# A change to a kernel

A Trainium2 kernel in raw Bass. Each change is traced through the code before it is run; then its result is given, and at the end why.

## The inputs

The reference program's inputs, by name, type and shape:

~~~text
x: float32 [2, 1024, 256]
ctx_768: float32 [2, 77, 192]
L0_xattn_ln1_w: float32 [256]
L0_xattn_ln1_b: float32 [256]
L0_xattn_ln2_w: float32 [192]
L0_xattn_ln2_b: float32 [192]
L0_xattn_ln3_w: float32 [256]
L0_xattn_ln3_b: float32 [256]
L0_xattn_Wq: float32 [256, 256]
L0_xattn_Wkv: float32 [192, 512]
L0_xattn_Wproj: float32 [256, 256]
L0_xattn_bproj: float32 [256]
L0_xattn_W1: float32 [256, 1024]
L0_xattn_b1: float32 [1024]
L0_xattn_W2: float32 [1024, 256]
L0_xattn_b2: float32 [256]
L1_xattn_ln1_g: float32 [256]
L1_xattn_ln1_b: float32 [256]
L1_xattn_ln2_g: float32 [256]
L1_xattn_ln2_b: float32 [256]
L1_xattn_ln3_g: float32 [256]
L1_xattn_ln3_b: float32 [256]
L1_xattn_sa_wq: float32 [256, 256]
L1_xattn_sa_bq: float32 [256]
L1_xattn_sa_wk: float32 [256, 256]
L1_xattn_sa_bk: float32 [256]
L1_xattn_sa_wv: float32 [256, 256]
L1_xattn_sa_bv: float32 [256]
L1_xattn_sa_wo: float32 [256, 256]
L1_xattn_sa_bo: float32 [256]
L1_xattn_ca_wq: float32 [256, 256]
L1_xattn_ca_bq: float32 [256]
L1_xattn_ca_wk: float32 [256, 192]
L1_xattn_ca_bk: float32 [256]
L1_xattn_ca_wv: float32 [256, 192]
L1_xattn_ca_bv: float32 [256]
L1_xattn_ca_wo: float32 [256, 256]
L1_xattn_ca_bo: float32 [256]
L1_xattn_mlp_w1: float32 [1024, 256]
L1_xattn_mlp_b1: float32 [1024]
L1_xattn_mlp_w2: float32 [256, 1024]
L1_xattn_mlp_b2: float32 [256]
~~~

## The kernel

This version passes the check below. Parts that the changes do not touch are left out, as marked.

~~~python
from contextlib import ExitStack
import concourse.bass as bass
from concourse import mybir
F32, F32R, BF16 = mybir.dt.float32, mybir.dt.float32r, mybir.dt.bfloat16
ALU, ACT, AX = mybir.AluOpType, mybir.ActivationFunctionType, mybir.AxisListType
P = 128
B, S, D, CTX, L = 2, 1024, 256, 192, 77
HEADS, HD, HID = 16, 16, 1024
T = B * S
NT = T // P
CH = 512
NC = T // CH
TPC = CH // P
CT = D // P
KT = S // P
HB = HID // P
EPS = 1e-5
SCALE = HD ** -0.5
GROUPS = 7
SK = GROUPS * HD
SKM = SK + 3
VW = 32
OW = HD + 1
CREDIT = 64
COLS, ROWS = {}, {}
# ... lines 26 to 30 left out
NCOLS = sum(w for _, w in COLS.values())
for _n in ("l0_bproj", "l0_b2", "sa_bv", "sa_bo", "ca_bo", "l1_b2", "ca_bv"):
    ROWS[_n] = len(ROWS)
WB_Q0, WB_P0, WB_SQ, WB_SK, WB_SV, WB_SO, WB_CQ, WB_CO, WB_W1, WB_W2 = 0, 1, 2, 3, 4, 5, 6, 7, 8, 12
NWB = 16
class Tally:
    def __init__(self, sem, start, total):
        self.sem, self.start, self.total = sem, start, total
    def at(self, n):
        return self.sem, n + self.start
    @property
    def end(self):
        return self.start + self.total
class Stage(dict):
    prev = w = b = None
    two = True
    nout = qk = 0
    def slot(self, c):
        return c % 2 if self.two else 0
    def freed(self, c, ct):
        return 2 * c + ct - (3 if self.two and c > 0 else 1)
def build(nc, x_d, ctx_d, w_d, wm_d, wkv_d, wck_d, wcv_d, cols_d, rows_d, out_d):
    es = ExitStack()
    with es:
        def sb(name, shape, dt):
            return es.enter_context(nc.sbuf_tensor(name, shape, dt))
        def scratch(name, n):
            return nc.dram_tensor(name, [D, 3, n], BF16, kind="Internal").ap()
        q_parts = [scratch("q_parts_l0", T), scratch("q_parts_self", T), scratch("q_parts_cross", T)]
        k_parts = scratch("k_parts_self", T)
        kc_parts = [scratch("kc_parts_l0", B * L), scratch("kc_parts_l1", B * L)]
        X = sb("X", [P, NT, D], F32)
        WH = sb("WH", [P, NWB, 512], F32R)
        WL = sb("WL", [P, NWB, 512], F32R)
        XTH = sb("XTH", [P, 2, CT, CH], F32R)
        XTL = sb("XTL", [P, 2, CT, CH], F32R)
        XN = sb("XN", [P, 2, TPC, D], F32)
        SCR = sb("SCR", [P, 6144], F32)
        STK = sb("STK", [P, 8, T], BF16)
        V = sb("V", [P, NT, D], F32)
        VS = sb("VS", [P, 2, B, KT, VW], F32)
        OU = sb("OU", [P, NT, HEADS, OW], F32)
        KSC = sb("KSC", [P, 2, HEADS, B * L], BF16)
        VC = sb("VC", [L, 2, B, D], F32)
        colv = sb("colv", [P, NCOLS], F32)
        rowv = sb("rowv", [P, len(ROWS), D], F32)
        identf = sb("identf", [P, P], F32)
        identb = sb("identb", [P, P], BF16)
        bst = sb("bst", [P, NT, 6], F32)
        mv = sb("mv", [P, NT, 2], F32)
        var_eps = sb("var_eps", [P, NT], F32)
        rstd = sb("rstd", [P, NT], F32)
        half = sb("half", [P, NT], F32)
        unused = sb("unused", [P, 2], F32)
        rsum = sb("rsum", [P, 2, TPC * HEADS], F32)
        nmax = sb("nmax", [P, 2, NT], F32)
        nres = sb("nres", [P, 2, NT], F32)
        nparts = sb("nparts", [P, 2, 3 * NT], BF16)
        nrow = sb("nrow", [3 * NT, 2, P], BF16)
        PS = es.enter_context(nc.psum_tensor("PS", [P, 8, 512], F32))
        XF = SCR[:, 0:2048].rearrange("p (a c n) -> p a c n", a=2, c=CT)
        RES = SCR[:, 2048:3072].rearrange("p (r n) -> p r n", r=2)
        QP = SCR[:, 3072:6144].bitcast(BF16).rearrange("p (s t n) -> p s t n", s=4, t=3)
        GF = SCR[:, 2048:3072].rearrange("p (r n) -> p r n", r=2)
        PT = SCR[:, 0:4096].rearrange("p (s n) -> p s n", s=2)
        OS = SCR[:, 4096:5120].rearrange("p (s n) -> p s n", s=2)
        RAW = STK[:, :, :].rearrange("p s n -> p (s n)").bitcast(F32).rearrange("p (b n) -> p b n", b=NWB)
        Vf = V[:, :, :].rearrange("p t c -> p (t c)")
        RAW2 = Vf.rearrange("p (b n) -> p b n", b=8)
        WCA = RAW[:, 8:10, :]
        WCB = RAW[0:CTX - P, 10:12, :]
        OUf = OU[:, :, :, :].rearrange("p t h w -> p (t h w)")
        CX = OUf[0:L, 0:384].rearrange("p (b c) -> p b c", b=B)
        CN = OUf[0:L, 384:768].rearrange("p (b c) -> p b c", b=B)
        YT = OUf[:, 768:768 + 4 * B * L].rearrange("p (k n) -> p k n", k=4)
        KR = OUf[:, 1408:1408 + 4 * B * L].rearrange("p (k n) -> p k n", k=4)
        KP = OUf[:, 2048:2048 + 6 * B * L].bitcast(BF16).rearrange("p (k t n) -> p k t n", k=4, t=3)
        def whl(w, blk, ct, off, n):
            return w[:, blk, ct * D + off:ct * D + off + n]
        def w1(w, ct, h):
            f = ct * HID + h * P
            return w[:, WB_W1 + f // 512, f % 512:f % 512 + P]
        def w2(w, h):
            f = h * D
            return w[:, WB_W2 + f // 512, f % 512:f % 512 + D]
        def col(name, i):
            return colv[:, COLS[name][0] + i:COLS[name][0] + i + 1]
        def row(name):
            return rowv[:, ROWS[name], :]
        sems, starts = {}, {}
        def stage(**totals):
            out = Stage()
            for name, total in totals.items():
                if name not in sems:
                    sems[name] = es.enter_context(nc.semaphore(name))
                    starts[name] = CREDIT
                out[name] = Tally(sems[name], starts[name], total)
                starts[name] += total
            return out
        ld = {n: es.enter_context(nc.semaphore("ld_" + n)) for n in ("x0", "x1", "x2", "x3", "ctx", "wq", "w", "wc", "cols", "rows", "mlp0", "mlp1")}
        s_const = es.enter_context(nc.semaphore("s_const"))
        s_const2 = es.enter_context(nc.semaphore("s_const2"))
        s_ones = es.enter_context(nc.semaphore("s_ones"))
        s_credit = es.enter_context(nc.semaphore("s_credit"))
        s_passed = es.enter_context(nc.semaphore("s_passed"))
        s_out = es.enter_context(nc.semaphore("s_out"))
        def front(nout, qk, prev=None, w=None, b=None):
            t = dict(bn=NT, bn2=NT if qk else 0, var=NC if qk else 0, rs=NC if qk else 0, xn=NT,
                     xn_pool=0 if qk else NT, tr=NC * CT, xf=NC * CT, xh=NC * CT, xl=NC * CT if qk else 0,
                     mm=nout * NC, ev=nout * NC)
            if qk:
                t |= dict(part1=qk * NC, part2=qk * NC, part3=qk * NC)
                t |= {f"stored{s}": 16 * qk * NC // 4 for s in range(4)}
            else:
                t |= dict(xb=NT)
            st = stage(**t)
            st.nout, st.qk, st.prev, st.w, st.b = nout, qk, prev, w, b
            return st
        def mlp(prev, w, b):
            st = stage(bn=NT, bn2=NT, var=NC, rs=NC, xn=NT, tr=NC * CT, xf=NC * CT, xh=NC * CT, xl=NC * CT,
                       m1=HB * NC, gelu=HB * NC, gh=HB * NC, gl=HB * NC, m2=(HB - 1) * NC, ev=NT, acc=NT, xb=NT)
            st.two, st.prev, st.w, st.b = False, prev, w, b
            return st
        def attention(keys_steps, loads, groups):
            n = HEADS
            ways = 4 if keys_steps == 1 else 2
            stacks = {f"stack{k}": loads * n // ways for k in range(ways)}
            return stage(**stacks, smax=groups * n, maxed=groups * n,
                         msplit=5 * n, mtr=n, mrow=n, mdma0=8 * n, mdma1=8 * n,
                         st=4 * keys_steps * n, exped=4 * keys_steps * n, vs=n, pv=4 * keys_steps * n,
                         os=n, otr=n, ou=n)
        cx = stage(c_bn=2, c_bn2=2, c_var=1, c_rs=1, c_n=2, c_tr=4, c_yt=4, c_mm=8, c_p1=4, c_r=4, c_p2=4, c_p3=4,
                   c_v=4, c_store=16 * 4, c_stack=16 * 14)
        split0 = stage(w_high=NWB, w_low=NWB)
        A0 = front(2, 2, None, "l0_ln1_w", "l0_ln1_b")
        C0 = attention(1, 32, 2)
        P0 = front(4, 0)
        M0 = mlp(P0, "l0_ln3_w", "l0_ln3_b")
        A1 = front(8, 4, M0, "l1_ln1_w", "l1_ln1_b")
        ones_set = stage(ones_rows=32)
        C1 = attention(KT, 80, NT)
        P1 = front(4, 0)
        A2 = front(2, 2, P1, "l1_ln2_w", "l1_ln2_b")
        split1 = stage(w_high=8, w_low=8)
        C2 = attention(1, 32, 2)
        P2 = front(4, 0)
        M1 = mlp(P2, "l1_ln3_w", "l1_ln3_b")
        def join(eng, st, names):
            for name in names.split():
                eng.wait_ge(st[name].sem, st[name].end)
        ALL_C = "stack0 stack1 smax maxed msplit mtr mrow mdma0 mdma1 st exped vs pv os otr ou"
        def pe_transposes(pe, st, c):
            s = st.slot(c)
            pe.wait_ge(*st["xn"].at(4 * c + 4))
            if st.w is None:
                pe.wait_ge(*st["xn_pool"].at(4 * c + 4))
            for ct in range(CT):
                pe.wait_ge(*st["xf"].at(st.freed(c, ct)))
                for t in range(TPC):
                    last = nc.tensor.transpose(PS[:, 2 * s + ct, t * P:(t + 1) * P],
                                               XN[:, s, t, ct * P:(ct + 1) * P], identf[:])
                last.then_inc(st["tr"].sem, 1)
        def split_mm(out, pairs):
            n = len(pairs)
            for k, (lh, ll, rh, rl) in enumerate(pairs):
                nc.tensor.matmul(out, lh, rh, start=(k == 0), stop=False)
                nc.tensor.matmul(out, ll, rh, start=False, stop=False)
                last = nc.tensor.matmul(out, lh, rl, start=False, stop=(k == n - 1))
            return last
        def pe_front(pe, st, tform, tokform, nxt=None):
            outs = [(blk, m, None) for blk, m in tform] + [(blk, None, t) for blk in tokform for t in range(TPC)]
            for c in range(NC):
                a = c % 2
                pe.wait_ge(*st["xl" if st.w else "xf"].at(2 * c + 2))
                for o, (blk, m, t) in enumerate(outs):
                    k = len(outs) * c + o
                    pe.wait_ge(*st["ev"].at(k - 3))
                    if m is not None:
                        out = PS[:, 4 + k % 4, :]
                        pairs = [(whl(WH, blk, ct, m * P, P), whl(WL, blk, ct, m * P, P),
                                  XTH[:, a, ct, :], XTL[:, a, ct, :]) for ct in range(CT)]
                    else:
                        out = PS[:, 4 + k % 4, 0:D]
                        pairs = [(XTH[:, a, ct, t * P:(t + 1) * P], XTL[:, a, ct, t * P:(t + 1) * P],
                                  whl(WH, blk, ct, 0, D), whl(WL, blk, ct, 0, D)) for ct in range(CT)]
                    split_mm(out, pairs).then_inc(st["mm"].sem, 1)
                    if o == len(outs) // 2 - 1:
                        if c < NC - 2:
                            pe_transposes(pe, st, c + 2)
                        elif nxt and c == NC - 1:
                            pe_transposes(pe, nxt, 0)
            if nxt and nxt.two:
                pe_transposes(pe, nxt, 1)
        def pe_mlp(pe, st, nxt=None):
            def m1(c, h):
                pe.wait_ge(*st["gelu"].at(8 * c + h - 1))
                split_mm(PS[:, 2 + h % 2, :], [(w1(WH, ct, h), w1(WL, ct, h), XTH[:, 0, ct, :], XTL[:, 0, ct, :])
                                               for ct in range(CT)]).then_inc(st["m1"].sem, 1)
            def m2(c, h):
                pe.wait_ge(*st["gh"].at(8 * c + h + 1))
                for t in range(TPC):
                    if h == 0:
                        pe.wait_ge(*st["ev"].at(4 * c + t - 3))
                    g = XTH[:, 1, h % 2, t * P:(t + 1) * P]
                    nc.tensor.matmul(PS[:, 4 + t, 0:D], g, w2(WH, h), start=(h == 0), stop=False)
                    nc.tensor.matmul(PS[:, 4 + t, 0:D], g, w2(WL, h), start=False, stop=False)
                pe.wait_ge(*st["gl"].at(8 * c + h + 1))
                for t in range(TPC):
                    mm = nc.tensor.matmul(PS[:, 4 + t, 0:D], XTL[:, 1, h % 2, t * P:(t + 1) * P], w2(WH, h),
                                          start=False, stop=(h == HB - 1))
                    if h == HB - 1:
                        mm.then_inc(st["acc"].sem, 1)
                    elif t == TPC - 1:
                        mm.then_inc(st["m2"].sem, 1)
            def chunk(c, last):
                pe.wait_ge(*st["xl"].at(2 * c + 2))
                m1(c, 0)
                for h in range(1, HB):
                    m1(c, h)
                    if h < HB - 1:
                        m2(c, h - 1)
                if not last:
                    pe_transposes(pe, st, c + 1)
                elif nxt:
                    pe_transposes(pe, nxt, 0)
                m2(c, HB - 2)
                m2(c, HB - 1)
            for c in range(NC):
                chunk(c, c == NC - 1)
            if nxt:
                join(pe, st, "gelu")
                pe_transposes(pe, nxt, 1)
        def pe_mrow(pe, st, h, par, out):
            pe.wait_ge(*st["msplit"].at(5 * h + 5))
            pe.wait_ge(*st["mrow"].at(h))
            pe.wait_ge(*st["ou"].at(out))
            pe.sem_inc(s_passed, 1)
            nc.tensor.transpose(PS[0:3 * NT, 7, 0:P // 2].bitcast(BF16), nparts[:, par, :], identb[:]
                                ).then_inc(st["mtr"].sem, 1)
        def pe_ot(pe, st, h, par):
            pe.wait_ge(*st["os"].at(h + 1))
            pe.wait_ge(*st["ou"].at(h))
            for i in range(TPC):
                last = nc.tensor.transpose(PS[:, 7, i * P:(i + 1) * P], OS[:, par, i * P:(i + 1) * P], identf[:])
            last.then_inc(st["otr"].sem, 1)
        def pe_cross(pe, st, layer):
            def smax(h, par, g):
                if g == 0:
                    pe.wait_ge(*st[f"stack{h % 4}"].at(32 * (h // 4) + 32))
                pe.wait_ge(*st["maxed"].at(2 * h + g - 1))
                for i in range(8):
                    tile = 8 * g + i
                    b = g
                    last = nc.tensor.matmul(PS[:, 2 * g + i // 4, (i % 4) * P:(i % 4) * P + L],
                                            STK[0:SK, h % 8, tile * P:(tile + 1) * P],
                                            KSC[0:SK, layer, h, b * L:(b + 1) * L], start=True, stop=True)
                last.then_inc(st["smax"].sem, 1)
            def score(h, par, j):
                if j == 0:
                    pe.wait_ge(*st[f"mdma{par}"].at(16 * half_of(h, par) + 16))
                pe.wait_ge(*st["exped"].at(4 * h + j - 1))
                b = j // 2
                nc.tensor.matmul(PS[0:L, 4 + j % 2, :], KSC[0:SKM, layer, h, b * L:(b + 1) * L],
                                 STK[0:SKM, h % 8, j * CH:(j + 1) * CH], start=True, stop=True
                                 ).then_inc(st["st"].sem, 1)
            def values(h, par, j):
                if j == 0:
                    pe.wait_ge(*st["vs"].at(h + 1))
                    pe.wait_ge(*st["os"].at(h))
                pe.wait_ge(*st["exped"].at(4 * h + j + 1))
                nc.tensor.matmul(PS[32 * j:32 * j + VW, 6, :], VS[0:L, par, j // 2, 0, :],
                                 PT[0:L, par, j * CH:(j + 1) * CH], start=True, stop=True
                                 ).then_inc(st["pv"].sem, 1)
# ... lines 304 to 318 left out
        def heads_until(n):
            return min(n, HEADS) if isinstance(n, int) else n
        def half_of(h, par):
            return (h - par) // 2
        def pipeline(unit, first=0, last=HEADS + 8):
            for u in range(first, last):
                unit(u, u % 2, lambda k, u=u: 0 <= u - k < HEADS)
        def self_lag(s, lag):
            g = s - lag
            return -(g // KT), g % KT
        def pipeline_self(eng, unit):
            for u in range(2):
                unit(u, u % 4, lambda k, u=u: 0 <= u - k < HEADS)
            with eng.Fori(0, 3) as i:
                for k in range(2, 6):
                    unit(4 * i + k, k % 4, lambda k: True)
            for u in range(14, HEADS + 3):
                unit(u, u % 4, lambda k, u=u: 0 <= u - k < HEADS)
        def score_banks(drain):
            return (4, 5, 0, 1) if drain else (4, 5, 4, 5)
        SELF_STEP = [(dict(m="max", s="score", v="values")[w[0]], int(w[1]))
                     for w in "m0 s0 m1 s1 v0 v1 v2 v3 s2 m2 s3 m3".split()]
        def pe_self(pe, st):
            def smax(h, m, i, n):
                if i == 0 and n == 0:
                    pe.wait_ge(*st[f"stack{m % 2}"].at(80 * half_of(h, m % 2) + 80))
                if n == 0:
                    pe.wait_ge(*st["maxed"].at(16 * h + i - 1))
                b = i // KT
                mm = nc.tensor.matmul(PS[:, 2 * (i % 2) + n, :], STK[0:SK, m, i * P:(i + 1) * P],
                                      STK[0:SK, m + 4, b * S + n * CH:b * S + (n + 1) * CH],
                                      start=True, stop=True)
                if n == 1:
                    mm.then_inc(st["smax"].sem, 1)
            def score(h, m, kt, j, drain, first):
                if kt == 0 and j == 0:
                    pe.wait_ge(*st[f"mdma{m % 2}"].at(16 * half_of(h, m % 2) + 16))
                banks = score_banks(drain)
                if drain and kt == 4 and j == 2:
                    join(pe, st, "maxed")
                pe.wait_ge(*st["exped"].at(32 * h + 4 * kt + j + 1 - (2 if first else len(set(banks)))))
                b = j // 2
                nc.tensor.matmul(PS[:, banks[j], :], STK[0:SKM, m + 4, b * S + kt * P:b * S + (kt + 1) * P],
                                 STK[0:SKM, m, j * CH:(j + 1) * CH], start=True, stop=True
                                 ).then_inc(st["st"].sem, 1)
            def values(h, par, kt, j):
                if kt == 0 and j == 0:
                    pe.wait_ge(*st["vs"].at(h + 1))
                    pe.wait_ge(*st["os"].at(h))
                pe.wait_ge(*st["exped"].at(32 * h + 4 * kt + j + 1))
                nc.tensor.matmul(PS[32 * j:32 * j + VW, 6, :], VS[:, par, j // 2, kt, :],
                                 PT[:, kt % 2, j * CH:(j + 1) * CH], start=(kt == 0), stop=(kt == KT - 1)
                                 ).then_inc(st["pv"].sem, 1)
# ... lines 372 to 390 left out
        def act_high(act, st, c):
            for ct in range(CT):
                act.wait_ge(*st["tr"].at(2 * c + ct + 1))
                act.wait_ge(*st["mm"].at(max(st.nout * (c - 1), 0)))
                nc.scalar.copy(XTH[:, c % 2, ct, :], PS[:, 2 * (c % 2) + ct, :]).then_inc(st["xh"].sem, 1)
        def act_xf(act, st, c):
            s = st.slot(c)
            for ct in range(CT):
                act.wait_ge(*st["tr"].at(2 * c + ct + 1))
                act.wait_ge(*st["xl"].at(st.freed(c, ct)))
                nc.scalar.activation(XF[:, s, ct, :], PS[:, 2 * s + ct, :], ACT.Identity,
                                     scale=col(st.w, ct), bias=col(st.b, ct)).then_inc(st["xf"].sem, 1)
        def act_part2(act, st, k):
            act.wait_ge(*st["ev"].at(st.nout * (k // st.qk) + k % st.qk + 1))
            nc.scalar.copy(QP[:, k % 4, 1, :], RES[:, k % 2, :]).then_inc(st["part2"].sem, 1)
        def act_xh(act, st, c):
            for ct in range(CT):
                act.wait_ge(*st["xf"].at(2 * c + ct + 1))
                if c > 1:
                    act.wait_ge(*st["mm"].at(st.nout * (c - 1)))
                elif st is A1:
                    join(act, M0, "acc" if c else "m1")
                elif st is A2:
                    act.wait_ge(*P1["mm"].at(16 if c else 12))
                nc.scalar.copy(XTH[:, c % 2, ct, :], XF[:, c % 2, ct, :]).then_inc(st["xh"].sem, 1)
        def act_front(act, st, biases, nxt=None, after={}):
            for c in range(NC):
                for o, (name, m) in enumerate(biases):
                    k = st.qk * c + o
                    act.wait_ge(*st["mm"].at(st.nout * c + o + 1))
                    act.wait_ge(*st[f"stored{k % 4}"].at(16 * (k // 4)))
                    nc.scalar.activation(QP[:, k % 4, 0, :], PS[:, 4 + (st.nout * c + o) % 4, :], ACT.Identity,
                                         bias=col(name, m)).then_inc(st["part1"].sem, 1)
                    if o > 0:
                        act_part2(act, st, k - 1)
                    if o == st.nout // 2 - 1 and c < NC - 2:
                        act_xf(act, st, c + 2)
                    if o == st.qk - 1:
                        act_part2(act, st, k)
                if biases and c < NC - 2:
                    act_xh(act, st, c + 2)
                if c in after:
                    after[c]()
                if not biases:
                    if c < NC - 2:
                        act_high(act, st, c + 2)
                    elif c == NC - 1:
                        if not nxt.two:
                            nc.scalar.activation(unused[:, 1:2], half[:, 0:1], ACT.Gelu)
                        join(act, st, "xf")
                        act_xf(act, nxt, 0)
                        if nxt.two:
                            act_xh(act, nxt, 0)
                            act_xf(act, nxt, 1)
                            act_xh(act, nxt, 1)
        def act_mlp(act, st, b1, nxt=None):
            def chunk(c, last):
                for h in range(HB):
                    act.wait_ge(*st["m1"].at(8 * c + h + 1))
                    act.wait_ge(*st["gl"].at(8 * c + h - 1))
                    nc.scalar.activation(GF[:, h % 2, :], PS[:, 2 + h % 2, :], ACT.Gelu, bias=col(b1, h)
                                         ).then_inc(st["gelu"].sem, 1)
                if not last:
                    act_xf(act, st, c + 1)
                elif nxt:
                    act_xf(act, nxt, 0)
                    act_xh(act, nxt, 0)
# ... lines 458 to 462 left out
        def out_view(h):
            return OU[:, :, h, :].rearrange("p (j i) w -> p j i w", i=TPC)
        BACK = PS[:, 7, :].rearrange("p (i j w) -> p j i w", i=TPC, j=4)[:, :, :, 0:OW]
        def act_cross(act, st):
            def unit(u, par, on):
                if on(7):
                    act.wait_ge(*st["otr"].at(u - 6))
                    nc.scalar.copy(out_view(u - 7), BACK).then_inc(st["ou"].sem, 1)
                if on(4):
                    h = u - 4
                    for j in range(4):
                        act.wait_ge(*st["st"].at(4 * h + j + 1))
                        act.wait_ge(*st["pv"].at(4 * h + j - 7))
                        nc.scalar.activation(PT[0:L, par, j * CH:(j + 1) * CH], PS[0:L, 4 + j % 2, :], ACT.Exp,
                                             scale=SCALE).then_inc(st["exped"].sem, 1)
# ... lines 478 to 499 left out
        def dve_stats(dve, st, c):
            s0 = 4 * c
            if st is A0:
                dve.wait_ge(ld[f"x{c}"], 16)
            else:
                dve.wait_ge(*st.prev["ev"].at(4 * c + 4))
            for t in range(TPC):
                nc.vector.bn_stats(bst[:, s0 + t, :], X[:, 4 * c + t, :]).then_inc(st["bn"].sem, 1)
            for t in range(TPC):
                dve.wait_ge(*st["bn"].at(4 * c + t + 1))
                dve.sem_inc(s_passed, 1)
                nc.vector.bn_aggr(mv[:, s0 + t, :], bst[:, s0 + t, :]).then_inc(st["bn2"].sem, 1)
        def divided(c, t):
            return (XN[:, c % 2, t, :].rearrange("p (h d) -> p h d", h=HEADS), OU[:, 4 * c + t, :, 0:HD],
                    rsum[:, c % 2, t * HEADS:(t + 1) * HEADS].rearrange("p (h o) -> p h o", o=1)
                    .to_broadcast([P, HEADS, HD]))
# ... lines 516 to 530 left out
        def dve_xl(dve, st, c):
            s = st.slot(c)
            for ct in range(CT):
                dve.wait_ge(*st["xh"].at(2 * c + ct + 1))
                if st.w:
                    nc.vector.tensor_tensor(XTL[:, s, ct, :], XF[:, s, ct, :], XTH[:, s, ct, :].bitcast(F32),
                                            ALU.subtract).then_inc(st["xl"].sem, 1)
                else:
                    nc.vector.tensor_tensor(XTL[:, s, ct, :], PS[:, 2 * s + ct, :], XTH[:, s, ct, :].bitcast(F32),
                                            ALU.subtract).then_inc(st["xf"].sem, 1)
        def stats_ahead(st, nxt, c):
            if c == NC - 2:
                return (0, 1) if nxt.two else (0,)
            return (2,) if nxt.two else ()
# ... lines 545 to 607 left out
        def dve_mrow(dve, st, h, par):
            dve.wait_ge(*st["mtr"].at(h + 1))
            dve.wait_ge(*st[f"mdma{par}"].at(16 * half_of(h, par)))
            nc.vector.tensor_copy(nrow[:, par, :], PS[0:3 * NT, 7, 0:P // 2].bitcast(BF16)
                                  ).then_inc(st["mrow"].sem, 1)
# ... lines 613 to 631 left out
            def unit(u, m, on):
                par = m % 2
                for s in range(KT):
                    if s == 2 and on(1):
                        dve_mrow(dve, st, u - 1, 1 - par)
                    if on(0):
                        for i in (2 * s, 2 * s + 1):
                            dve.wait_ge(*st["smax"].at(16 * u + i + 1))
                            if i == 0:
                                dve.wait_ge(*st["msplit"].at(5 * (u - 1)))
                            nc.vector.tensor_reduce(nmax[:, par, i:i + 1], PS[:, 2 * (i % 2):2 * (i % 2) + 2, :],
                                                    AX.XY, ALU.max, negate=True).then_inc(st["maxed"].sem, 1)
            pipeline_self(dve, unit)
        def pool_copy(out, in_):
            return nc.gpsimd.tensor_scalar(out, in_, 1.0, 0.0, ALU.mult, ALU.add)
        def pool_rstd(pool, st, c):
            at = slice(4 * c, 4 * c + 4)
            pool.wait_ge(*st["bn2"].at(4 * c + 4))
            pool.sem_inc(s_passed, 1)
            nc.gpsimd.tensor_scalar(var_eps[:, at], mv[:, at, 1], EPS, 1.0, ALU.add, ALU.mult
                                    ).then_inc(st["var"].sem, 1)
            pool.wait_ge(*st["var"].at(c + 1))
            pool.sem_inc(s_passed, 1)
            nc.gpsimd.tensor_tensor(rstd[:, at], var_eps[:, at], half[:, at], ALU.pow).then_inc(st["rs"].sem, 1)
        def pool_xh(pool, st, c):
            for ct in range(CT):
                pool.wait_ge(*st["xf"].at(2 * c + ct + 1))
                pool.sem_inc(s_passed, 1)
                if c == 0:
                    pool.wait_ge(*st.prev["mm"].at(12))
                else:
                    pool.wait_ge(*st["m1"].at(8 * c))
                pool_copy(XTH[:, 0, ct, :], XF[:, 0, ct, :]).then_inc(st["xh"].sem, 1)
        def pool_divide(pool, st, c):
            pool.wait_ge(*st["bn"].at(4 * c + 4))
            pool.wait_ge(*st["tr"].at(2 * c - 2 if c else 0))
            for t in range(TPC // 2, TPC):
                nc.gpsimd.tensor_tensor(*divided(c, t), ALU.mult).then_inc(st["xn_pool"].sem, 2)
# ... lines 670 to 713 left out
            for c in range(NC):
                chunk(c, c == NC - 1)
        def pool_msplit(pool, st, h, par, ngroups):
            pool.wait_ge(*st["maxed"].at(ngroups * (h + 1)))
            pool.sem_inc(s_passed, 1)
            pool.wait_ge(*st["mtr"].at(h - 1))
            pool.sem_inc(s_passed, 1)
            src = nmax
            for k in range(3):
                part = nparts[:, par, NT * k:NT * (k + 1)]
                pool_copy(part, src[:, par, :]).then_inc(st["msplit"].sem, 1)
                pool.wait_ge(*st["msplit"].at(5 * h + 2 * k + 1))
                pool.sem_inc(s_passed, 1)
                if k < 2:
                    nc.gpsimd.tensor_tensor(nres[:, par, :], src[:, par, :], part, ALU.subtract
                                            ).then_inc(st["msplit"].sem, 1)
                    pool.wait_ge(*st["msplit"].at(5 * h + 2 * k + 2))
                    pool.sem_inc(s_passed, 1)
                    src = nres
        def pool_bias(st, bias, tiles):
            for t in tiles:
                nc.gpsimd.tensor_tensor(X[:, t, :], X[:, t, :], row(bias), ALU.add).then_inc(st["xb"].sem, 1)
        def pool_cross(pool, st, layer, Pj, bias):
            def unit(u, par, on):
                if on(4):
                    h = u - 4
                    pool.wait_ge(*st["pv"].at(4 * (h - 1)))
                    pool.sem_inc(s_passed, 1)
                    nc.gpsimd.tensor_copy(VS[0:L, par, :, 0, 0:HD], VC[:, layer, :, bass.ds(h * HD, HD)]
                                          ).then_inc(st["vs"].sem, 1)
                if on(0):
                    pool_msplit(pool, st, u, par, 2)
                if HEADS <= u < HEADS + 4:
                    pool_bias(Pj, bias, range(4 * (u - HEADS), 4 * (u - HEADS) + 4))
            pipeline(unit)
        def pool_self(pool, st):
            Vv = V[:, :, :].rearrange("p (b k) c -> p b k c", b=B)
            def unit(u, m, on):
                par = m % 2
                if on(1):
                    h = u - 1
                    pool.wait_ge(*st["pv"].at(32 * (h - 1)))
                    pool.sem_inc(s_passed, 1)
                    nc.gpsimd.tensor_copy(VS[:, 1 - par, :, :, 0:HD], Vv[:, :, :, bass.ds(h * HD, HD)]
                                          ).then_inc(st["vs"].sem, 1)
                if on(0):
                    pool_msplit(pool, st, u, par, NT)
            pipeline_self(pool, unit)
        def sp_store_parts(sp, st, dests, ks):
            for k in ks:
                c = k // st.qk
                dst, m = dests[k % st.qk]
                sp.wait_ge(*st["part3"].at(k + 1))
                sp.dma_start(dst[m * P:(m + 1) * P, :, c * CH:(c + 1) * CH], QP[:, k % 4, :, :]
                             ).then_inc(st[f"stored{k % 4}"].sem, 16)
        def load_q(sp, st, way, h, slot, src):
            parts = src[bass.ds(h * HD, HD), :, :].rearrange("(g d) t n -> g (d t) n", g=1)
            sp.dma_start(STK[0:96, slot, :], parts.to_broadcast([2, 48, T])).then_inc(st[f"stack{way}"].sem, 16)
            sp.dma_start(STK[96:SK, slot, :], src[bass.ds(h * HD, HD), 0, :]).then_inc(st[f"stack{way}"].sem, 16)
        def load_k(sp, st, way, h, slot, src):
            for g in range(2):
                sp.dma_start(STK[48 * g:48 * g + 48, slot, :], src[bass.ds(h * HD, HD), g:g + 1, :]
                             .to_broadcast([HD, 3, T])).then_inc(st[f"stack{way}"].sem, 16)
            sp.dma_start(STK[96:SK, slot, :], src[bass.ds(h * HD, HD), 2, :]).then_inc(st[f"stack{way}"].sem, 16)
        def store_mrow(sp, st, h, par, slot):
            sp.wait_ge(*st["mrow"].at(h + 1))
            sp.dma_start(STK[SK:SKM, slot, :],
                         nrow[:, par, :]
                         ).then_inc(st[f"mdma{par}"].sem, 16)
        def sp_cross(sp, st, src, A, stores):
            def load(h, par):
                sp.wait_ge(*st["st"].at(4 * (h - 7)))
                sp.wait_ge(*st[f"stack{h % 4}"].at(32 * (h // 4)))
                load_q(sp, st, h % 4, h, h % 8, src)
            def unit(u, par, on):
                if on(2):
                    store_mrow(sp, st, u - 2, par, (u - 2) % 8)
                if u == 4:
                    join(sp, A, "stored1 stored3")
                if on(-4):
                    load(u + 4, par)
            load(0, 0)
            stores()
            for h in range(1, 4):
                load(h, h % 2)
            pipeline(unit, last=HEADS + 2)
        def sp_self(sp, st, stores):
            def load(h, m):
                par = m % 2
                sp.wait_ge(*st["st"].at(32 * (h - 3)))
                sp.wait_ge(*st[f"stack{par}"].at(80 * half_of(h, par)))
                load_q(sp, st, par, h, m, q_parts[1])
                load_k(sp, st, par, h, m + 4, k_parts)
            def unit(u, m, on):
                if on(1):
                    store_mrow(sp, st, u - 1, (m + 1) % 2, (m - 1) % 4)
                if on(-2):
                    load(u + 2, (m + 2) % 4)
            load(0, 0)
            stores()
            load(1, 1)
            join(sp, A1, "stored2 stored3")
            pipeline_self(sp, unit)
        block = es.enter_context(nc.Block())
        qk0 = [("zero", 0), ("zero", 1)]
        qk1 = [("sa_bq", 0), ("sa_bk", 0), ("sa_bq", 1), ("sa_bk", 1)]
        qk2 = [("ca_bq", 0), ("ca_bq", 1)]
        @block.sync
        def _(sp):
            for counting in sems.values():
                sp.sem_inc(counting, CREDIT)
            def load_x(c):
                b, h = c // 2, c % 2
                sp.dma_start(X[:, 4 * c:4 * c + 4, :], x_d[b, h * CH:(h + 1) * CH, :].rearrange("(t p) c -> p t c", p=P)
                             ).then_inc(ld[f"x{c}"], 16)
            sp.dma_start(colv[:], cols_d).then_inc(ld["cols"], 16)
            sp.dma_start(CX[:], ctx_d.rearrange("b t c -> t b c")).then_inc(ld["ctx"], 16)
            load_x(0)
            sp.dma_start(RAW[:, 0:2, :], w_d[:, 0:2, :]).then_inc(ld["wq"], 16)
            load_x(1)
            sp.dma_start(WCA[:, 0, :], wkv_d[0:P, :]).then_inc(ld["wc"], 16)
            sp.dma_start(WCB[:, 0, :], wkv_d[P:CTX, :]).then_inc(ld["wc"], 16)
            for i, w in enumerate((wck_d, wcv_d)):
                sp.dma_start(WCA[:, 1, i * D:(i + 1) * D], w[0:P, :]).then_inc(ld["wc"], 16)
                sp.dma_start(WCB[:, 1, i * D:(i + 1) * D], w[P:CTX, :]).then_inc(ld["wc"], 16)
            load_x(2)
            load_x(3)
            sp.dma_start(rowv[:], rows_d.rearrange("(o r) c -> o r c", o=1).to_broadcast([P, len(ROWS), D])
                         ).then_inc(ld["rows"], 16)
            sp.dma_start(RAW[:, 2:8, :], w_d[:, 2:8, :]).then_inc(ld["w"], 16)
            q_dests = [(q_parts[0], 0), (q_parts[0], 1)]
            sp_store_parts(sp, A0, q_dests, range(2))
            def store_context(layer):
                for i in (2 * layer, 2 * layer + 1):
                    sp.wait_ge(*cx["c_p3"].at(i + 1))
                    sp.dma_start(kc_parts[layer][(i % 2) * P:(i % 2 + 1) * P, :, :],
                                 KP[:, i, :, :]).then_inc(cx["c_store"].sem, 16)
            def stack_context(layer):
                sp.wait_ge(*cx["c_store"].at(32 * layer + 32))
                for g in range(GROUPS):
                    rows = slice(48 * (g // 3) + g % 3, 48 * (g // 3) + 48, 3) if g < 6 else slice(96, SK)
                    sp.dma_start(KSC[rows, layer, :, :],
                                 kc_parts[layer][:, g // 3, :].rearrange("(h d) n -> d h n", d=HD)
                                 ).then_inc(cx["c_stack"].sem, 16)
            sp.dma_start(RAW2, w_d[:, 8:NWB, :]).then_inc(ld["mlp0"], 16)
            sp_store_parts(sp, A0, q_dests, range(2, 4))
            store_context(0)
            sp.wait_ge(s_ones, 1)
            stack_context(0)
            store_context(1)
            sp_store_parts(sp, A0, q_dests, range(4, 7))
            join(sp, A0, "stored0 stored2")
            sp.wait_ge(*split0["w_low"].at(8))
            join(sp, cx, "c_mm")
            sp_cross(sp, C0, q_parts[0], A0, lambda: sp_store_parts(sp, A0, q_dests, range(7, 8)))
            stack_context(1)
            join(sp, C0, "st")
            ones = KSC[SK:SKM, :, :, :].rearrange("p l h n -> p (l h n)")[:, 0:2 * T].rearrange("p (s n) -> p s n", s=2)
            for k in range(2):
                sp.dma_start(STK[SK:SKM, 4 + 2 * k:6 + 2 * k, :], ones).then_inc(ones_set["ones_rows"].sem, 16)
            qk_dests = [(q_parts[1], 0), (k_parts, 0), (q_parts[1], 1), (k_parts, 1)]
            sp_store_parts(sp, A1, qk_dests, range(14))
            join(sp, A1, "stored0 stored1")
            join(sp, C0, "smax st")
            join(sp, ones_set, "ones_rows")
            sp_self(sp, C1, lambda: sp_store_parts(sp, A1, qk_dests, range(14, 16)))
            join(sp, C1, "vs")
            sp.dma_start(RAW2, wm_d).then_inc(ld["mlp1"], 16)
            qc_dests = [(q_parts[2], 0), (q_parts[2], 1)]
            sp_store_parts(sp, A2, qc_dests, range(7))
            join(sp, A2, "stored0 stored2")
            join(sp, C1, "st")
            sp_cross(sp, C2, q_parts[2], A2, lambda: sp_store_parts(sp, A2, qc_dests, range(7, 8)))
            for c in range(NC):
                sp.wait_ge(*M1["ev"].at(4 * c + 4))
                b, h = c // 2, c % 2
                sp.dma_start(out_d[b, h * CH:(h + 1) * CH, :].rearrange("(t p) c -> p t c", p=P),
                             X[:, 4 * c:4 * c + 4, :]).then_inc(s_out, 16)
            sp.wait_ge(s_out, 16 * NC)
        @block.tensor
        def _(pe):
            pe.wait_ge(s_const, 3)
            pe.wait_ge(ld["ctx"], 16)
            for layer in (1, 0):
                src = CX if layer else CN
                if layer == 0:
                    pe.wait_ge(*cx["c_n"].at(2))
                for k, (c0, cn) in enumerate(((0, P), (P, CTX - P))):
                    for b in range(B):
                        last = nc.tensor.transpose(PS[0:cn, 4 + 2 * layer + k, b * L:(b + 1) * L],
                                                   src[:, b, c0:c0 + cn], identf[0:L, 0:L])
                    last.then_inc(cx["c_tr"].sem, 1)
            pe_transposes(pe, A0, 0)
            pe.wait_ge(ld["wc"], 96)
            pe.wait_ge(*cx["c_yt"].at(4))
            for i in range(4):
                layer, m = i // 2, i % 2
                nc.tensor.matmul(PS[:, 4 + i, 0:B * L], WCA[:, layer, m * P:(m + 1) * P], YT[:, 2 * layer, :],
                                 start=True, stop=False)
                nc.tensor.matmul(PS[:, 4 + i, 0:B * L], WCB[:, layer, m * P:(m + 1) * P],
                                 YT[0:CTX - P, 2 * layer + 1, :], start=False, stop=True
                                 ).then_inc(cx["c_mm"].sem, 1)
            pe_transposes(pe, A0, 1)
            for i in range(4):
                layer, b = i // 2, i % 2
                pe.wait_ge(*cx["c_r"].at(i + 1))
                nc.tensor.matmul(PS[0:L, 4 + i, 0:D], YT[:, 2 * layer, b * L:(b + 1) * L], WCA[:, layer, D:2 * D],
                                 start=True, stop=False)
                nc.tensor.matmul(PS[0:L, 4 + i, 0:D], YT[0:CTX - P, 2 * layer + 1, b * L:(b + 1) * L],
                                 WCB[:, layer, D:2 * D], start=False, stop=True).then_inc(cx["c_mm"].sem, 1)
            join(pe, cx, "c_v")
            pe.wait_ge(*split0["w_low"].at(2))
            pe_front(pe, A0, [(WB_Q0, 0), (WB_Q0, 1)], [])
            join(pe, A0, "xf ev")
            pe.wait_ge(*cx["c_stack"].at(16 * GROUPS))
            pe.wait_ge(s_const2, 2)
            pe.wait_ge(s_ones, 2)
            def project(C, Pj, blk, nxt):
                join(pe, C, "maxed exped os ou")
                pe_transposes(pe, Pj, 0)
                pe_transposes(pe, Pj, 1)
                pe_front(pe, Pj, [], [blk], nxt)
            pe_cross(pe, C0, 0)
            pe.wait_ge(*split0["w_low"].at(8))
            project(C0, P0, WB_P0, M0)
            join(pe, split0, "w_low")
            pe_mlp(pe, M0, A1)
            pe_front(pe, A1, [(WB_SQ, 0), (WB_SK, 0), (WB_SQ, 1), (WB_SK, 1)], [WB_SV])
            join(pe, A1, "xf ev")
            pe_self(pe, C1)
            project(C1, P1, WB_SO, A2)
            pe_front(pe, A2, [(WB_CQ, 0), (WB_CQ, 1)], [])
            join(pe, A2, "xf ev")
            join(pe, cx, "c_stack")
            pe_cross(pe, C2, 1)
            project(C2, P2, WB_CO, M1)
            join(pe, split1, "w_low")
            pe_mlp(pe, M1)
        @block.scalar
        def _(act):
            act.wait_ge(ld["cols"], 16)
            def high(blk):
                nc.scalar.copy(WH[:, blk, :], RAW[:, blk, :]).then_inc(split0["w_high"].sem, 1)
            for layer in (1, 0):
                for k, cn in enumerate((P, CTX - P)):
                    i = 2 * layer + k
                    act.wait_ge(*cx["c_tr"].at((3 if layer == 0 else 1) + k))
                    if layer:
                        y = nc.scalar.copy(YT[0:cn, i, :], PS[0:cn, 4 + i, 0:B * L])
                    else:
                        y = nc.scalar.activation(YT[0:cn, i, :], PS[0:cn, 4 + i, 0:B * L], ACT.Identity,
                                                 scale=col("l0_ln2_w", k)[0:cn], bias=col("l0_ln2_b", k)[0:cn])
                    y.then_inc(cx["c_yt"].sem, 1)
            act.wait_ge(ld["wq"], 16)
            high(0)
            high(1)
            act_xf(act, A0, 0)
            act_xh(act, A0, 0)
            for i in range(4):
                act.wait_ge(*cx["c_mm"].at(i + 1))
                nc.scalar.activation(KP[:, i, 0, :], PS[:, 4 + i, 0:B * L], ACT.Identity,
                                     bias=col("ca_bk" if i > 1 else "zero", i % 2)).then_inc(cx["c_p1"].sem, 1)
            act_xf(act, A0, 1)
            act_xh(act, A0, 1)
            def act_mlp_weights(split, loaded):
                act.wait_ge(loaded, 16)
                for k in range(8):
                    nc.scalar.copy(WH[:, WB_W1 + k, :], RAW2[:, k, :]).then_inc(split["w_high"].sem, 1)
            def highs():
                act.wait_ge(ld["w"], 16)
                for blk in range(2, 8):
                    high(blk)
            act_front(act, A0, qk0, None, {0: highs})
            act_mlp_weights(split0, ld["mlp0"])
            join(act, A0, "xl part3 stored0 stored1 stored2 stored3")
            join(act, cx, "c_store")
            def project(C, Pj, nxt):
                join(act, C, "pv otr")
                act_high(act, Pj, 0)
                act_high(act, Pj, 1)
                act_front(act, Pj, [], nxt)
            act_cross(act, C0)
            project(C0, P0, M0)
            act_mlp(act, M0, "l0_b1", A1)
            act_front(act, A1, qk1)
            join(act, A1, "xl part3 stored0 stored1 stored2 stored3")
            join(act, P0, "xn xn_pool")
            act_self(act, C1)
            project(C1, P1, A2)
            act_front(act, A2, qk2)
            join(act, M0, "acc")
            act_mlp_weights(split1, ld["mlp1"])
            join(act, A2, "xl part3 stored0 stored1 stored2 stored3")
            join(act, P1, "xn xn_pool")
            act_cross(act, C2)
            project(C2, P2, M1)
            act_mlp(act, M1, "l1_b1")
        @block.vector
        def _(dve):
            nc.vector.memset(KSC[96:P, :, :, :], 1.0).then_inc(s_ones, 1)
            dve.wait_ge(ld["ctx"], 16)
            for b in range(B):
                nc.vector.bn_stats(bst[0:L, b, :], CX[:, b, :]).then_inc(cx["c_bn"].sem, 1)
            for b in range(B):
                dve.wait_ge(*cx["c_bn"].at(b + 1))
                nc.vector.bn_aggr(mv[0:L, b, :], bst[0:L, b, :]).then_inc(cx["c_bn2"].sem, 1)
            dve.wait_ge(*cx["c_rs"].at(1))
            for b in range(B):
                nc.vector.tensor_scalar(CN[:, b, :], CX[:, b, :], mv[0:L, b, 0:1], rstd[0:L, b:b + 1],
                                        ALU.subtract, ALU.mult).then_inc(cx["c_n"].sem, 1)
            dve.wait_ge(s_const, 4)
            nc.vector.tensor_copy(identb[:], identf[:]).then_inc(s_ones, 1)
            def low(blk):
                dve.wait_ge(*split0["w_high"].at(blk + 1))
                nc.vector.tensor_tensor(WL[:, blk, :], RAW[:, blk, :], WH[:, blk, :].bitcast(F32), ALU.subtract
                                        ).then_inc(split0["w_low"].sem, 1)
            dve_stats(dve, A0, 0)
            dve_norm(dve, A0, 0)
            dve_stats(dve, A0, 1)
            dve_norm(dve, A0, 1)
            dve_stats(dve, A0, 2)
            low(0)
            low(1)
            dve.wait_ge(ld["cols"], 16)
            for i in range(4):
                dve.wait_ge(*cx["c_p1"].at(i + 1))
                nc.vector.scalar_tensor_tensor(KR[:, i, :], PS[:, 4 + i, 0:B * L],
                                               col("ca_bk" if i > 1 else "zero", i % 2), KP[:, i, 0, :],
                                               ALU.add, ALU.subtract).then_inc(cx["c_r"].sem, 1)
            dve_xl(dve, A0, 0)
            dve.wait_ge(ld["rows"], 16)
            for i in range(4):
                dve.wait_ge(*cx["c_mm"].at(5 + i))
                if i < 2:
                    v = nc.vector.tensor_copy(VC[:, 0, i, :], PS[0:L, 4 + i, 0:D])
                else:
                    v = nc.vector.tensor_tensor(VC[:, 1, i - 2, :], PS[0:L, 4 + i, 0:D], row("ca_bv")[0:L], ALU.add)
                v.then_inc(cx["c_v"].sem, 1)
            def context_parts():
                for i in range(4):
                    dve.wait_ge(*cx["c_r"].at(i + 1))
                    nc.vector.tensor_copy(KP[:, i, 1, :], KR[:, i, :]).then_inc(cx["c_p2"].sem, 1)
                for i in range(4):
                    dve.wait_ge(*cx["c_p2"].at(i + 1))
                    nc.vector.tensor_tensor(KP[:, i, 2, :], KR[:, i, :], KP[:, i, 1, :], ALU.subtract
                                            ).then_inc(cx["c_p3"].sem, 1)
            def lows(blocks):
                for blk in blocks:
                    low(blk)
            dve_front(dve, A0, qk0, None, None, {0: context_parts, 1: lambda: lows(range(2, 5)),
                                                 2: lambda: lows(range(5, 8))})
            def dve_mlp_weights(split, before):
                for k in range(8):
                    dve.wait_ge(*split["w_high"].at(before + k + 1))
                    nc.vector.tensor_tensor(WL[:, WB_W1 + k, :], RAW2[:, k, :], WH[:, WB_W1 + k, :].bitcast(F32),
                                            ALU.subtract).then_inc(split["w_low"].sem, 1)
            dve_mlp_weights(split0, 8)
            join(dve, A0, "part3 stored0 stored1 stored2 stored3")
            def project(C, Pj, nxt):
                join(dve, C, "ou")
                for c in range(2):
                    dve_norm(dve, Pj, c)
                dve_xl(dve, Pj, 0)
                dve_front(dve, Pj, [], "x", nxt)
            dve_cross(dve, C0)
            project(C0, P0, M0)
            dve_mlp(dve, M0, A1)
            dve_front(dve, A1, qk1, "v")
            dve_self(dve, C1)
            project(C1, P1, A2)
            dve_front(dve, A2, qk2, None)
            dve_mlp_weights(split1, 0)
            join(dve, A2, "part3 stored0 stored1 stored2 stored3")
            dve_cross(dve, C2)
            project(C2, P2, M1)
            dve_mlp(dve, M1)
        @block.gpsimd
        def _(pool):
            nc.gpsimd.memset(identf[:], 0.0).then_inc(s_const, 1)
            nc.gpsimd.memset(half[:], -0.5).then_inc(s_const, 1)
            pool.wait_ge(s_const, 1)
            nc.gpsimd.affine_select(out=identf[:], in_=identf[:], compare_op=ALU.not_equal, fill=1.0, base=0,
                                    pattern=[[-1, P]], channel_multiplier=1).then_inc(s_const, 2)
            nc.gpsimd.memset(VS[:], 0.0).then_inc(s_const2, 1)
            pool.wait_ge(s_const2, 1)
            nc.gpsimd.memset(VS[:, :, :, :, HD:HD + 1], 1.0).then_inc(s_const2, 1)
            pool.wait_ge(*cx["c_bn2"].at(2))
            nc.gpsimd.tensor_scalar(var_eps[0:L, 0:2], mv[0:L, 0:2, 1], EPS, 1.0, ALU.add, ALU.mult
                                    ).then_inc(cx["c_var"].sem, 1)
            join(pool, cx, "c_var")
            pool.wait_ge(s_const, 4)
            nc.gpsimd.tensor_tensor(rstd[0:L, 0:2], var_eps[0:L, 0:2], half[0:L, 0:2], ALU.pow
                                    ).then_inc(cx["c_rs"].sem, 1)
            join(pool, cx, "c_n")
            pool_rstd(pool, A0, 0)
            pool_rstd(pool, A0, 1)
            pool_rstd(pool, A0, 2)
            pool_front(pool, A0)
            pool.wait_ge(s_const2, 2)
            pool.wait_ge(ld["rows"], 16)
            join(pool, cx, "c_v")
            def project(Pj, nxt):
                pool_divide(pool, Pj, 0)
                pool_divide(pool, Pj, 1)
                pool_front(pool, Pj, nxt)
            join(pool, A0, "xn")
            pool_cross(pool, C0, 0, P0, "l0_bproj")
            project(P0, M0)
# ... lines 1122 to 1133 left out
def kernel(**inputs):
# ... lines 1135 to 1139 left out
    def square(w):
        k, n = w.shape
        return w.reshape(k // P, P, n).transpose(1, 0, 2).reshape(P, -1, 512)
# ... lines 1143 to 1153 left out
    for name, (at, width) in COLS.items():
# ... lines 1155 to 1165 left out
    args = [nc.dram_tensor(k, v.shape, mybir.dt.from_np(v.dtype), kind="ExternalInput").ap()
            for k, v in arrays.items()]
    out = nc.dram_tensor("out", (B, S, D), F32, kind="ExternalOutput").ap()
# ... lines 1169 to 1172 left out
~~~

## The check

Each version is built for the chip and then run in the instruction-level simulator with its race detector on. The run must end, and the outputs must be finite and agree with the reference within bounds. A version can fail by a data race, a semaphore race, a deadlock, NaN or inf, wrong values, a read of memory that it has not written, or a refusal by the build. The simulator fills memory that was never written with NaN and refuses most reads of bytes that still belong to an earlier tile. The race detector takes semaphore waits and drains, with what follows from them, as order. Queue order serves between TensorE's matmuls and transposes, except in the row-tile case below; on another engine it does not order a compute instruction's write after an earlier compute instruction's read, whatever the distance. It also counts as data races, when nothing orders them, two engines on one PSUM bank and 32-partition quadrant, reads included; two matmuls from different row tiles of one tiling mode into one bank and quadrant; and two Pool instructions in which different Q7 cores both read or both write the same 16 partitions, the cores being counted from each operand's start partition. A wait on an engine's compute instruction covers its earlier compute instructions. Most reads of SBUF or PSUM bytes last written under another tensor's name are refused, padding included.

## Change 1, to the kernel above

~~~diff
--- before.py
+++ after.py
@@ -841,6 +841,7 @@
             sp.dma_start(rowv[:], rows_d.rearrange("(o r) c -> o r c", o=1).to_broadcast([P, len(ROWS), D])
                          ).then_inc(ld["rows"], 16)
             sp.dma_start(RAW[:, 2:8, :], w_d[:, 2:8, :]).then_inc(ld["w"], 16)
+            sp.dma_start(RAW2, w_d[:, 8:NWB, :]).then_inc(ld["mlp0"], 16)
             q_dests = [(q_parts[0], 0), (q_parts[0], 1)]
             sp_store_parts(sp, A0, q_dests, range(2))
             def store_context(layer):
@@ -855,13 +856,11 @@
                     sp.dma_start(KSC[rows, layer, :, :],
                                  kc_parts[layer][:, g // 3, :].rearrange("(h d) n -> d h n", d=HD)
                                  ).then_inc(cx["c_stack"].sem, 16)
-            sp.dma_start(RAW2, w_d[:, 8:NWB, :]).then_inc(ld["mlp0"], 16)
-            sp_store_parts(sp, A0, q_dests, range(2, 4))
             store_context(0)
+            store_context(1)
             sp.wait_ge(s_ones, 1)
             stack_context(0)
-            store_context(1)
-            sp_store_parts(sp, A0, q_dests, range(4, 7))
+            sp_store_parts(sp, A0, q_dests, range(2, 7))
             join(sp, A0, "stored0 stored2")
             sp.wait_ge(*split0["w_low"].at(8))
             join(sp, cx, "c_mm")
~~~

### Trace

1. Hunks in order.
 - Hunk 1 puts `sp.dma_start(RAW2, w_d[:, 8:NWB, :])` (V bytes, semaphore `ld["mlp0"]`) ahead of the stores of parts 0 and 1.
 - Hunk 2a removes that load from its old place, and removes `sp_store_parts(..., range(2, 4))` ahead of `store_context(0)`.
 - Hunk 2b puts `store_context(1)` directly after `store_context(0)`, before `sp.wait_ge(s_ones, 1)` and `stack_context(0)`. It touches KP slots 2 and 3, kc_parts[1] and `c_store`.
 - Hunk 2c merges the part stores into `range(2, 7)` after `stack_context(0)`.

2. RAW2 load. RAW2 is V viewed as 8 blocks of 512: 16*256 = 4096 floats per partition, the same as 8*512. The old place had only the `part3` waits of parts 0 and 1 in front of it. Does anything touch V before that? The printed prologue uses RAW (on STK), CX and YT (on OU) and VC, none of them V. The first printed readers are `act_mlp_weights(split0, ld["mlp0"])`, which waits for 16, and `dve_mlp_weights`, which waits on `w_high`. One DMA increments `mlp0`, so 16 means complete. No conflict here.

3. Waits delayed for parts 2 and 3. Could holding these stores back lock the front? ACT waits `stored{k % 4}` at 16*(k//4).
 - k = 0..3 wait for 0 more.
 - k = 4 needs stored0 at 16 and k = 5 needs stored1 at 16, both from `range(2)`, still issued early.
 - k = 6 needs stored2 at 16 and k = 7 needs stored3 at 16, which come from the merged loop.
 SP must therefore get through the context section without needing part 6 or 7.

4. What the context section needs: `c_p3` at 1, 2, 3, 4, `s_ones` at 1, and `c_store`. `context_parts` is passed under key 0 of the `dve_front` dictionary and produces all four `c_p3` increments in one call. It waits only for `c_r` and `c_p2`. `c_r` comes from the DVE prologue after `c_p1`, which follows `c_mm` 1..4 on ACT and PE. None of these waits for a stored2 or stored3 increment. The body of `dve_front` is left out, but key 0 evidently belongs to chunk 0, as `after[c]()` does in `act_front`. `s_ones` is the first DVE memset. There is no cycle, and after it `range(2, 7)` releases parts 6 and 7 in time. Part 7 is still stored inside `sp_cross`.

5. Counting `c_store`. `cx` has `c_store=16 * 4`, start 64 (CREDIT). `store_context(layer)` issues two DMAs of +16 each. `stack_context(layer)` waits with `sp.wait_ge(*cx["c_store"].at(32 * layer + 32))`, so layer 0 waits for 96.
 - Before: at the layer 0 wait only DMAs i = 0 and 1 had been issued. The reachable maximum was 64+32 = 96, so 96 meant both had landed.
 - After: DMAs i = 0, 1, 2, 3 have all been issued. The maximum is 64+64 = 128, yet the wait is still 96.

6. Does anything between force i = 0 and 1 to finish first? The lines before i = 2 and i = 3 are only `sp.wait_ge(*cx["c_p3"].at(i + 1))`, which is DVE progress, and `sp.wait_ge(s_ones, 1)`. Neither is a completion of a store. Could the queue give the order? All four go out on SP. The Trainium skill's DMA page says completion is not FIFO per issuing engine, and that two in-flight DMAs on one semaphore can fill each other's count. Each of these transfers has 128 partitions and runs on 16 engines that finish independently. Thus 32 increments may be i = 2 and i = 3 complete, or any mixture such as 8 from each of the four. The value 96 no longer identifies the layer 0 stores.

7. Consequence. After the wait, seven DMAs read `kc_parts[0][:, g // 3, :]` into KSC. The writers are the stores of KP slots 0 and 1. With the wait satisfiable by layer 1 increments, that DRAM read is also unordered with the writes. The semaphore wait is met first in the stream; the unordered read follows it.

8. Remaining places. `stack_context(1)` waits for 64+64 = 128, the full total, so it stays exact. `c_stack` at 112 on PE counts the seven layer 0 DMAs. The next seven are issued after `sp_cross`, whose loads wait on `st` from PE, which is beyond that PE wait. `join(sp, A0, "stored0 stored2")` follows stores 0..6, giving 32 each. Those semaphores keep earlier usage: store 4 follows `part3` of 5, which rests on ACT's stored0 wait, so stored0 has one DMA outstanding. No second fault appears.

9. Weighing. No deadlock is visible, and the V load is clean. The fault is the `c_store` wait of 96 with four DMAs outstanding. It does not depend on unlucky values for detection, since nothing orders the layer 1 increments after the wait. The data race on kc_parts[0] is its result and comes at the following DMAs. The forecast is a semaphore race, with a data race report as the nearest alternative.

Verdict before the run: it fails with a semaphore race (chance of passing: 4 in 100).

### Result

The version failed with a semaphore race.

~~~text
SemaphoreRace: SP (I-144) waits for semaphore $131 c_store >= 96, which can be met by SP (I-135) (incremented it to 80), SP (I-137) (incremented it to 96) and also by SP (I-139) (incremented it to 112), SP (I-141) (incremented it to 128): on hardware the wait may pass after either.
~~~

## Trying a fix

Steps 5 and 6 found this: I-144 is the wait for 96 in `stack_context(0)`; I-135 and I-137 are the layer 0 stores, I-139 and I-141 those of layer 1. The repair must await all four, 128, since all are issued before either call.

~~~diff
--- before.py
+++ after.py
@@ -851,5 +851,5 @@
                                  KP[:, i, :, :]).then_inc(cx["c_store"].sem, 16)
             def stack_context(layer):
-                sp.wait_ge(*cx["c_store"].at(32 * layer + 32))
+                join(sp, cx, "c_store")
                 for g in range(GROUPS):
                     rows = slice(48 * (g // 3) + g % 3, 48 * (g // 3) + 48, 3) if g < 6 else slice(96, SK)
~~~

The end of `c_store` is 64 + 64 = 128, reached only when all four stores have landed, so no further increment can stand in for a missing one, and the reads of `kc_parts[0]` are ordered too. `stack_context(1)` waits for the same value as before. The new risk is a deadlock, but all four stores precede the wait and need only `c_p3`. A hidden fault in the left-out `dve_front` is the remaining doubt. Chance of passing: 94 in 100.

The patched version passed the check.

The run confirms that waiting for all four context stores clears the race and that the new SP order ends without deadlock; the patched version was not run on a chip. The patch cures the fault with more order than needed: the layer 0 stack loads now also wait for both layer 1 stores, so that overlap is given up. A semaphore for each layer would keep it, so the sentence above that the repair must await all four is too strong. No run tested the RAW2 or part-store hunks alone.

## Why change 1 failed

For a wait for at least a count, an increment it did not count that can stand in for a missing one is safe only when it is ordered after the wait or after the increments that were counted. The layer 1 increments were ordered after neither, which is what the message reports. The Trainium skill's DMA page gives the reason: DMAs in flight on one semaphore can fill each other's count. In the passing kernel `store_context(1)` stood after `stack_context(0)`, so the wait came first.

A chip could be harmed too: the stack DMAs could read `kc_parts[0]` before its stores land and fill KSC with stale keys (not run).

The trace in hindsight. The forecast was right, and steps 5 and 6 decided it.

One detail in step 6 is false. It lists `sp.wait_ge(s_ones, 1)` among "the lines before i = 2 and i = 3", but that wait comes after both of those stores; the waits directly in front of them are the `c_p3` waits. The conclusion stands.

Step 4 rested partly on the left-out body of `dve_front`, inferring when key 0 runs. The patched version, which keeps every hunk of the change, ended without deadlock and so settles that doubt. It also agrees with steps 2 and 8, where the early RAW2 load and the part stores were found clean.

To carry over. When a DMA is moved ahead of a wait on the semaphore it increments, recount every increment that can be in flight at that wait. A partial count over several outstanding DMAs does not show which ones landed, even when all are issued from one queue.
